# A change to a kernel

A Trainium2 kernel in raw Bass. Each change is traced through the code before it is run; then its result is given, and at the end why.

## The inputs

From the reference program:

~~~python
kernel_name = 'mk_cond_resid_d1_seqx_r8_9592f3'
_drawn_inputs = setup_inputs
def setup_inputs(seed: int=0):
    np.random.seed(seed)
    _w = jnp.asarray
    def _rec_inputs():
        import jax
        import jax.numpy as jnp
        _rk = jax.random.key(seed)
        x = -0.000125 + 0.9999 * jax.random.normal(jax.random.fold_in(_rk, 1), (64, 32, 512), jnp.float32)
        _lenS = 32 - jax.random.randint(jax.random.fold_in(_rk, 7), (64,), 0, max(1, 32 // 4) + 1, jnp.int32)
        _lenS2 = 32 - jax.random.randint(jax.random.fold_in(_rk, 8), (64,), 0, max(1, 32 // 4) + 1, jnp.int32)
        itok_B_0_7 = jax.random.randint(jax.random.fold_in(_rk, 11), (64,), 0, 8, jnp.int32)
        return (x, itok_B_0_7)
    x, itok_B_0_7 = _rec_inputs()
    def _L0_cond_setup():
        import jax, jax.numpy as jnp
        import numpy as np
        TOP_K = 2
        LANG_BIAS = 5.0
        SCALING = 32.0 / 16.0
        LANGUAGE_PAD_ID = -1
        key = jax.random.key(seed)
        ks = jax.random.split(key, 6)
        B, T, D, O, E, R = (4, 256, 512, 512, 8, 16)
        x = jax.random.normal(ks[0], (B, T, D), dtype=jnp.float32)
        language_ids = jax.random.randint(ks[1], (B,), 0, E).astype(jnp.int64)
        W = jax.random.normal(ks[2], (O, D), dtype=jnp.float32) * (1.0 / np.sqrt(D))
        Wr = jax.random.normal(ks[3], (E, D), dtype=jnp.float32) * (1.0 / np.sqrt(D))
        A = jax.random.normal(ks[4], (E, R, D), dtype=jnp.float32) * (1.0 / np.sqrt(D))
        Bm = jax.random.normal(ks[5], (O, R), dtype=jnp.float32) * 0.0
        Bm = jnp.broadcast_to(Bm, (E, O, R)) + jax.random.normal(ks[5], (E, O, R), dtype=jnp.float32) * 0.02
        return {'x': x, 'language_ids': language_ids, 'W': W, 'Wr': Wr, 'A': A, 'B': Bm}
    _L0_cond_all = _L0_cond_setup()
    _L0_cond_in = {k: v for k, v in _L0_cond_all.items() if k in ('W', 'Wr', 'A', 'B')}
    del _L0_cond_all
    return {'x': x, 'itok_B_0_7': itok_B_0_7, 'L0_cond_W': _L0_cond_in['W'], 'L0_cond_Wr': _L0_cond_in['Wr'], 'L0_cond_A': _L0_cond_in['A'], 'L0_cond_B': _L0_cond_in['B']}
def setup_inputs(seed=0):
    import zlib
    import numpy as np
    out = dict(_drawn_inputs(seed))
    spreads = {}
    factors = {'L0_cond_Wr': 5.002}
    for name, (base, spread) in spreads.items():
        noise = np.random.default_rng([zlib.crc32(name.encode()), seed]).standard_normal(out[name].shape)
        drawn = base * np.exp(spread * noise) if base else spread * noise
        out[name] = jnp.asarray(drawn.astype(out[name].dtype))
    for name, factor in factors.items():
        out[name] = (out[name] * factor).astype(out[name].dtype)
    return out
~~~

## The kernel

This version passes the check below.

~~~python
import concourse.bass as bass
from concourse import mybir
from contextlib import ExitStack
FP32 = mybir.dt.float32
FP32R = mybir.dt.float32r
BF16 = mybir.dt.bfloat16
I32 = mybir.dt.int32
U32 = mybir.dt.uint32
ALU = mybir.AluOpType
ACT = mybir.ActivationFunctionType
P = 128
SEQS, SEQ_LEN, D = 64, 32, 512
O = 512
E, R = 8, 16
TOKENS = SEQS * SEQ_LEN
TILES = TOKENS // P
KC = D // P
BANK = 512
ER = E * R
BASE = O // 2
REST = O - BASE
HEADS = REST + ER + E
SLOTS = 4
BATCH = 3
SQUARE = 32
PAIRS = 6
X_LOADS = {3: (6, 3), 5: (9, 3), 7: (12, 4)}
LANG_BIAS = 5.0
SCALING = 2.0
WARM_UP = 7
WIDTH = HEADS + BASE
FIRST = (0, 1)
FIRST_X = len(FIRST) * P
IDS = 4
MOVED = range(1, 14)
LAG = 3
def cond_resid_program(nc: bass.Bass, first: bass.AP, xT: bass.AP, x: bass.AP,
                       b: bass.AP, gh_blocks: bass.AP, out: bass.AP):
    ctx = ExitStack()
    with ctx:
        def sb(name, shape, dt=FP32):
            return ctx.enter_context(nc.sbuf_tensor(name, shape, dt))
        def ps(name):
            return ctx.enter_context(nc.psum_tensor(name, [P, BANK], FP32))
        def sem(name):
            return ctx.enter_context(nc.semaphore(name))
        first_sb = sb("first_sb", [P, KC, FIRST_X + IDS + WIDTH])
        xT_sb = sb("xT_sb", [P, TILES - len(FIRST), KC * P])
        x_sb = sb("x_sb", [P, TILES, D])
        out_sb = sb("out_sb", [P, TILES, O])
        w_hi = sb("w_hi", [P, KC, WIDTH], FP32R)
        w_lo = sb("w_lo", [P, KC, WIDTH], FP32R)
        b_sb = sb("b_sb", [ER, O])
        b_hi = sb("b_hi", [ER, O], FP32R)
        b_lo = sb("b_lo", [ER, O], FP32R)
        expert = sb("expert", [P, E], I32)
        bias = sb("bias", [P, E])
        ident = sb("ident", [P, P])
        x_hi = sb("x_hi", [P, SLOTS, KC * P], FP32R)
        x_lo = sb("x_lo", [P, SLOTS, KC * P], FP32R)
        gh = [sb(f"gh{s}", [P, ER]) for s in range(SLOTS)]
        blocks = [sb(f"blocks{s}", [P, ER]) for s in range(SLOTS)]
        ghT = [sb(f"ghT{s}", [ER, P]) for s in range(SLOTS)]
        ghT_hi = [sb(f"ghT_hi{s}", [ER, P], FP32R) for s in range(SLOTS)]
        ghT_lo = [sb(f"ghT_lo{s}", [ER, P], FP32R) for s in range(SLOTS)]
        logits = sb("logits", [P, E])
        top = sb("top", [P, E])
        top_at = sb("top_at", [P, E], U32)
        top_atf = sb("top_atf", [P, 2])
        e2 = sb("e2", [P, 1])
        den = sb("den", [P, 1])
        rden = sb("rden", [P, 1])
        second = sb("second", [P, E])
        gate = sb("gate", [P, E])
        base_ps = [ps(f"base_ps{s}") for s in range(SLOTS)]
        heads_ps = [ps(f"heads_ps{s}") for s in range(SLOTS)]
        ghT_ps = {0: base_ps[3][:, BASE:BASE + P]}
        for t in range(MOVED[-1] + 1, TILES):
            ghT_ps[t] = base_ps[(t + 1) % SLOTS][:, BASE:BASE + P]
        x_landed = sem("x_landed")
        xT_third = sem("xT_third")
        xT_group = sem("xT_group")
        x_first = [sem(f"x_first{i}") for i in range(2)]
        x_group = sem("x_group")
        wh_landed = sem("wh_landed")
        wb_landed = sem("wb_landed")
        wb1_landed = sem("wb1_landed")
        chunk_landed = [sem(f"chunk_landed{k}") for k in range(1, KC)]
        b_landed = sem("b_landed")
        out_stored = sem("out_stored")
        ident_zeroed = sem("ident_zeroed")
        ident_made = sem("ident_made")
        expert_made = sem("expert_made")
        bias_made = sem("bias_made")
        wh_hi_made = sem("wh_hi_made")
        w_hi_made = sem("w_hi_made")
        w_lo_made = sem("w_lo_made")
        b_hi_made = sem("b_hi_made")
        b_lo_made = sem("b_lo_made")
        chunk_hi_made = sem("chunk_hi_made")
        chunk_lo_made = sem("chunk_lo_made")
        x_hi_made = sem("x_hi_made")
        x_lo_made = sem("x_lo_made")
        heads_done = sem("heads_done")
        base_done = sem("base_done")
        logits_made = sem("logits_made")
        top_made = sem("top_made")
        top_at_made = sem("top_at_made")
        top_atf_made = sem("top_atf_made")
        e2_made = sem("e2_made")
        den_made = sem("den_made")
        rden_made = sem("rden_made")
        second_made = sem("second_made")
        gate_made = sem("gate_made")
        gh_made = sem("gh_made")
        transposed = sem("transposed")
        blocks_made = sem("blocks_made")
        blocks_stored = sem("blocks_stored")
        ghT_landed = [sem(f"ghT_landed{i}") for i in range(2)]
        tail_hi_made = sem("tail_hi_made")
        tail_lo_made = sem("tail_lo_made")
        ghT_hi_made = sem("ghT_hi_made")
        ghT_lo_made = sem("ghT_lo_made")
        lora_heads_done = sem("lora_heads_done")
        lora_base_done = sem("lora_base_done")
        heads_read = sem("heads_read")
        out_made = sem("out_made")
        heads_cols, base_cols, all_cols = slice(0, HEADS), slice(HEADS, WIDTH), slice(0, WIDTH)
        chunks = [slice(k * P, (k + 1) * P) for k in range(KC)]
        first_x = [first_sb[:, k, 0:FIRST_X].rearrange("p (t c) -> p t c", c=P) for k in range(KC)]
        ids_at = FIRST_X
        ids_sb = first_sb[:, 0, ids_at:ids_at + 1].bitcast(I32)
        w_sb = first_sb[:, :, FIRST_X + IDS:]
        w = first[:, :, FIRST_X + IDS:]
        block = ctx.enter_context(nc.Block())
        @block.sync
        def _(sp):
            def load(dst, src, t, n, landed):
                sp.dma_start(dst[:, bass.ds(t, n), :], src[:, bass.ds(t, n), :]).then_inc(landed, 16)
            def store(t, n):
                sp.dma_start(out[:, bass.ds(t, n), :], out_sb[:, bass.ds(t, n), :]).then_inc(out_stored, 16)
            def load_xT(t, n, landed):
                load(xT_sb, xT, t - len(FIRST), n, landed)
            def blocks_out(t):
                sp.wait_ge(blocks_made, t - MOVED[0] + 1)
                sp.dma_start(gh_blocks[t], blocks[t % SLOTS][:, :]).then_inc(blocks_stored, 16)
            def ghT_in(t):
                sp.wait_ge(blocks_stored, 16 * (t - MOVED[0] + 1))
                sp.dma_start(ghT[t % SLOTS][:, :].rearrange("p (i c) -> p i c", c=SQUARE),
                              gh_blocks[t].rearrange("(i r) (j c) -> (r j) i c", r=SQUARE,
                                                     c=SQUARE)).then_inc(ghT_landed[t % 2], 16)
            sp.dma_start(first_sb[:, 0, 0:FIRST_X + IDS], first[:, 0, 0:FIRST_X + IDS]).then_inc(x_landed, 16)
            sp.dma_start(w_sb[:, 0, base_cols], w[:, 0, base_cols]).then_inc(wb_landed, 16)
            sp.dma_start(w_sb[:, 1, base_cols], w[:, 1, base_cols]).then_inc(wb1_landed, 16)
            for k in range(2, KC):
                sp.dma_start(first_sb[:, k, :], first[:, k, :]).then_inc(chunk_landed[k - 1], 16)
            load_xT(2, 1, xT_third)
            sp.dma_start(b_sb[:, :], b).then_inc(b_landed, 16)
            load_xT(3, BATCH, xT_group)
            load(x_sb, x, 0, BATCH, x_first[0])
            load(x_sb, x, BATCH, BATCH, x_first[1])
            for t in MOVED:
                blocks_out(t)
                if t % 2 == 0 and PAIRS + t - 2 < TILES:
                    sp.wait_ge(xT_group, 16 * (t // 2))
                    load_xT(PAIRS + t - 2, 2, xT_group)
                elif t in X_LOADS:
                    at, n = X_LOADS[t]
                    if at > X_LOADS[LAG][0]:
                        sp.wait_ge(x_group, 16 * ((t - LAG) // 2))
                    load(x_sb, x, at, n, x_group)
                ghT_in(t)
                if t >= LAG:
                    sp.wait_ge(out_made, t - LAG + 1)
                    store(t - LAG, 1)
            for t in range(MOVED[-1] - LAG + 1, TILES - 2):
                sp.wait_ge(out_made, t + 1)
                store(t, 1)
            for t in range(TILES - 2, TILES):
                sp.wait_ge(heads_read, t + 1)
                sp.dma_start(out[:, t, BASE:O], out_sb[:, t, BASE:O]).then_inc(out_stored, 16)
                sp.wait_ge(out_made, t + 1)
                sp.dma_start(out[:, t, 0:BASE], out_sb[:, t, 0:BASE]).then_inc(out_stored, 16)
            sp.wait_ge(out_stored, 16 * (TILES - 2 + 4))
        @block.gpsimd
        def _(pool):
            nc.gpsimd.memset(ident[:, :], 0.0).then_inc(ident_zeroed, 1)
            nc.gpsimd.iota(expert[:, :], pattern=[[1, E]], base=0, channel_multiplier=0).then_inc(expert_made, 1)
            pool.wait_ge(ident_zeroed, 1)
            nc.gpsimd.affine_select(out=ident[:, :], in_=ident[:, :], compare_op=ALU.not_equal, fill=1.0, base=0,
                                    pattern=[[-1, P]], channel_multiplier=1).then_inc(ident_made, 1)
            def x_lower(t, s):
                pool.wait_ge(x_hi_made, t - 1)
                nc.gpsimd.tensor_tensor(x_lo[:, s, :], xT_sb[:, t - len(FIRST), :], x_hi[:, s, :].bitcast(FP32),
                                        ALU.subtract).then_inc(x_lo_made, 1)
            def chunk_lower(k, tiles):
                nc.gpsimd.tensor_tensor(x_lo[:, tiles, chunks[k]], first_x[k][:, tiles, :],
                                        x_hi[:, tiles, chunks[k]].bitcast(FP32), ALU.subtract).then_inc(chunk_lo_made, 1)
            for k in range(KC):
                pool.wait_ge(chunk_hi_made, k + 1)
                if k == 1:
                    chunk_lower(k, slice(0, 1))
                    chunk_lower(k, slice(1, 2))
                else:
                    chunk_lower(k, slice(0, 2))
            pool.wait_ge(b_lo_made, 1)
            x_lower(2, 2)
            x_lower(3, 3)
            with pool.Fori(0, TILES // SLOTS - 1) as g:
                for j in range(SLOTS, 2 * SLOTS):
                    x_lower(SLOTS * g + j, j % SLOTS)
        @block.scalar
        def _(act):
            def chunk_upper(k):
                nc.scalar.activation(x_hi[:, 0:2, chunks[k]], first_x[k], ACT.Copy).then_inc(chunk_hi_made, 1)
            def w_upper(k, cols):
                nc.scalar.activation(w_hi[:, k, cols], w_sb[:, k, cols], ACT.Copy).then_inc(w_hi_made, 1)
            def x_upper(t):
                s = t % SLOTS
                if t < 3:
                    act.wait_ge(xT_third, 16)
                elif t < PAIRS:
                    act.wait_ge(xT_group, 16)
                else:
                    act.wait_ge(xT_group, 16 * ((t - PAIRS) // 2 + 2))
                if t >= SLOTS:
                    act.wait_ge(base_done, t - SLOTS + 1)
                nc.scalar.activation(x_hi[:, s, :], xT_sb[:, t - len(FIRST), :], ACT.Copy).then_inc(x_hi_made, 1)
            def ghT_upper(t):
                s = t % SLOTS
                if t in MOVED:
                    act.wait_ge(ghT_landed[t % 2], 16 * ((t - MOVED[0]) // 2 + 1))
                    nc.scalar.activation(ghT_hi[s][:, :], ghT[s][:, :], ACT.Copy).then_inc(ghT_hi_made, 1)
                elif t < MOVED[0]:
                    act.wait_ge(transposed, t + 1)
                    nc.scalar.activation(ghT_hi[s][:, :], ghT_ps[t], ACT.Copy).then_inc(ghT_hi_made, 1)
                else:
                    act.wait_ge(transposed, t - len(MOVED) + 1)
                    nc.scalar.activation(ghT_hi[s][:, :], ghT_ps[t], ACT.Copy).then_inc(tail_hi_made, 1)
            def exponential(t):
                act.wait_ge(top_made, t + 1)
                nc.scalar.activation(e2[:, :], top[:, 0:1], ACT.Exp, scale=-1.0,
                                     bias=top[:, 1:2]).then_inc(e2_made, 1)
            act.dma_start(w_sb[:, 0, heads_cols], w[:, 0, heads_cols]).then_inc(wh_landed, 16)
            act.dma_start(first_sb[:, 1, 0:FIRST_X + IDS + HEADS],
                          first[:, 1, 0:FIRST_X + IDS + HEADS]).then_inc(chunk_landed[0], 16)
            act.wait_ge(x_landed, 16)
            chunk_upper(0)
            act.wait_ge(wb_landed, 16)
            w_upper(0, base_cols)
            for k in range(1, KC):
                act.wait_ge(chunk_landed[k - 1], 16)
                chunk_upper(k)
                if k == 1:
                    act.wait_ge(wb1_landed, 16)
                    w_upper(k, base_cols)
                else:
                    w_upper(k, all_cols)
            x_upper(2)
            act.wait_ge(b_landed, 16)
            nc.scalar.activation(b_hi[:, :], b_sb[:, :], ACT.Copy).then_inc(b_hi_made, 1)
            x_upper(3)
            exponential(0)
            exponential(1)
            ghT_upper(0)
            exponential(2)
            t0, t1, t2 = range(TILES - 3, TILES)
            for t in range(LAG, t0):
                if t > LAG:
                    ghT_upper(t - LAG)
                x_upper(t + 1)
                exponential(t)
            x_upper(t1)
            ghT_upper(t0 - 3)
            exponential(t0)
            ghT_upper(t0 - 2)
            x_upper(t2)
            ghT_upper(t0 - 1)
            exponential(t1)
            exponential(t2)
            ghT_upper(t0)
            ghT_upper(t1)
            ghT_upper(t2)
        @block.vector
        def _(dve):
            def ghT_lower(t):
                s = t % SLOTS
                if t in MOVED:
                    dve.wait_ge(ghT_hi_made, t + 1)
                    nc.vector.tensor_tensor(ghT_lo[s][:, :], ghT[s][:, :], ghT_hi[s][:, :].bitcast(FP32),
                                            ALU.subtract).then_inc(ghT_lo_made, 1)
                elif t < MOVED[0]:
                    dve.wait_ge(ghT_hi_made, t + 1)
                    nc.vector.tensor_tensor(ghT_lo[s][:, :], ghT_ps[t], ghT_hi[s][:, :].bitcast(FP32),
                                            ALU.subtract).then_inc(ghT_lo_made, 1)
                else:
                    dve.wait_ge(tail_hi_made, t - MOVED[-1])
                    nc.vector.tensor_tensor(ghT_lo[s][:, :], ghT_ps[t], ghT_hi[s][:, :].bitcast(FP32),
                                            ALU.subtract).then_inc(tail_lo_made, 1)
            def in_blocks(t, s):
                dve.wait_ge(gh_made, t + 1)
                nc.vector.transpose(blocks[s][:, :].rearrange("p (j c) -> p j c", c=SQUARE),
                                    gh[s][:, :].rearrange("p (r j) -> p j r", r=SQUARE)).then_inc(blocks_made, 1)
            def best_two(t):
                s = t % SLOTS
                dve.wait_ge(heads_done, t + 1)
                nc.vector.tensor_tensor(logits[:, :], heads_ps[s][:, HEADS - E:HEADS], bias[:, :],
                                        ALU.add).then_inc(logits_made, 1)
                dve.wait_ge(bias_made, 1)
                dve.wait_ge(logits_made, t + 1)
                nc.vector.max(top[:, :], logits[:, :]).then_inc(top_made, 1)
                dve.wait_ge(bias_made, 1)
                dve.wait_ge(top_made, t + 1)
                nc.vector.max_index(top_at[:, :], top[:, :], logits[:, :]).then_inc(top_at_made, 1)
                dve.wait_ge(top_at_made, t + 1)
                nc.vector.tensor_copy(top_atf[:, :], top_at[:, 0:2]).then_inc(top_atf_made, 1)
                dve.wait_ge(e2_made, t + 1)
                nc.vector.tensor_scalar(den[:, :], e2[:, :], 1.0, 1.0 / SCALING, ALU.add, ALU.mult).then_inc(den_made, 1)
            def gates(t):
                dve.wait_ge(top_atf_made, t + 1)
                nc.vector.tensor_scalar(second[:, :], expert[:, :], top_atf[:, 1:2], e2[:, :],
                                        ALU.is_equal, ALU.mult).then_inc(second_made, 1)
                dve.wait_ge(den_made, t + 1)
                nc.vector.reciprocal(rden[:, :], den[:, :]).then_inc(rden_made, 1)
                dve.wait_ge(second_made, t + 1)
                nc.vector.scalar_tensor_tensor(gate[:, :], expert[:, :], top_atf[:, 0:1], second[:, :],
                                               ALU.is_equal, ALU.add).then_inc(gate_made, 1)
            def gated(t):
                s = t % SLOTS
                dve.wait_ge(rden_made, t + 1)
                dve.wait_ge(gate_made, t + 1)
                nc.vector.scalar_tensor_tensor(
                    gh[s][:, :].rearrange("p (e r) -> p e r", r=R),
                    heads_ps[s][:, REST:REST + ER].rearrange("p (e r) -> p e r", r=R), rden[:, :],
                    gate[:, :].rearrange("p (e a) -> p e a", a=1).to_broadcast([P, E, R]),
                    ALU.mult, ALU.mult).then_inc(gh_made, 1)
            def out_rest(t):
                s = t % SLOTS
                dve.wait_ge(lora_heads_done, t + 1)
                if t < 2 * BATCH:
                    dve.wait_ge(x_first[t // BATCH], 16)
                else:
                    dve.wait_ge(x_group, 16 * min(t // BATCH - 1, len(X_LOADS)))
                nc.vector.tensor_tensor(out_sb[:, t, BASE:O], heads_ps[s][:, 0:REST], x_sb[:, t, BASE:O],
                                        ALU.add).then_inc(heads_read, 1)
            def out_base(t):
                s = t % SLOTS
                dve.wait_ge(lora_base_done, t + 1)
                nc.vector.tensor_tensor(out_sb[:, t, 0:BASE], base_ps[s][:, 0:BASE], x_sb[:, t, 0:BASE],
                                        ALU.add).then_inc(out_made, 1)
            def w_lower(k, cols):
                nc.vector.tensor_tensor(w_lo[:, k, cols], w_sb[:, k, cols], w_hi[:, k, cols].bitcast(FP32),
                                        ALU.subtract).then_inc(w_lo_made, 1)
            def heads_upper(k):
                nc.vector.tensor_copy(w_hi[:, k, heads_cols], w_sb[:, k, heads_cols]).then_inc(wh_hi_made, 1)
            dve.wait_ge(wh_landed, 16)
            heads_upper(0)
            dve.wait_ge(wh_hi_made, 1)
            w_lower(0, heads_cols)
            dve.wait_ge(w_hi_made, 1)
            w_lower(0, base_cols)
            dve.wait_ge(expert_made, 1)
            dve.wait_ge(x_landed, 16)
            nc.vector.tensor_scalar(bias[:, :], expert[:, :], ids_sb, LANG_BIAS, ALU.is_equal,
                                    ALU.mult).then_inc(bias_made, 1)
            dve.wait_ge(chunk_landed[0], 16)
            heads_upper(1)
            dve.wait_ge(wh_hi_made, 2)
            w_lower(1, heads_cols)
            dve.wait_ge(w_hi_made, 2)
            w_lower(1, base_cols)
            for k in range(2, KC):
                dve.wait_ge(w_hi_made, k + 1)
                w_lower(k, heads_cols)
                w_lower(k, base_cols)
            dve.wait_ge(b_hi_made, 1)
            nc.vector.tensor_tensor(b_lo[:, :], b_sb[:, :], b_hi[:, :].bitcast(FP32),
                                    ALU.subtract).then_inc(b_lo_made, 1)
            best_two(0)
            gates(0)
            gated(0)
            best_two(1)
            gates(1)
            gated(1)
            in_blocks(1, 1)
            ghT_lower(0)
            best_two(2)
            gates(2)
            gated(2)
            out_rest(0)
            in_blocks(2, 2)
            best_two(3)
            out_base(0)
            ghT_lower(1)
            gates(3)
            out_rest(1)
            gated(3)
            in_blocks(3, 3)
            best_two(4)
            out_base(1)
            ghT_lower(2)
            gates(4)
            gated(4)
            in_blocks(4, 0)
            t0, t1, t2 = range(TILES - 3, TILES)
            for t in range(LAG + 2, t0 - 1):
                if t > LAG + 2:
                    ghT_lower(t - LAG)
                out_rest(t - LAG)
                best_two(t)
                gates(t)
                gated(t)
                out_base(t - LAG)
                in_blocks(t, t % SLOTS)
            ghT_lower(t0 - 4)
            best_two(t0 - 1)
            out_rest(t0 - 4)
            gates(t0 - 1)
            gated(t0 - 1)
            in_blocks(t0 - 1, (t0 - 1) % SLOTS)
            out_base(t0 - 4)
            ghT_lower(t0 - 3)
            best_two(t0)
            ghT_lower(t0 - 2)
            out_rest(t0 - 3)
            gates(t0)
            gated(t0)
            in_blocks(t0, t0 % SLOTS)
            out_base(t0 - 3)
            out_rest(t0 - 2)
            out_base(t0 - 2)
            ghT_lower(t0 - 1)
            best_two(t1)
            gates(t1)
            gated(t1)
            out_rest(t0 - 1)
            out_base(t0 - 1)
            best_two(t2)
            ghT_lower(t0)
            ghT_lower(t1)
            gates(t2)
            gated(t2)
            out_rest(t0)
            out_base(t0)
            out_rest(t1)
            ghT_lower(t2)
            out_base(t1)
            out_rest(t2)
            out_base(t2)
        @block.tensor
        def _(pe):
            def product(dst, s, cols, k, n, last_n=2):
                xs = x_lo if n == 2 else x_hi
                ws = w_lo if n == 1 else w_hi
                return nc.tensor.matmul(dst, xs[:, s, chunks[k]], ws[:, k, cols],
                                        start=(k == 0 and n == 0), stop=(k == KC - 1 and n == last_n))
            def heads_product(s, k, n, last_n=2):
                return product(heads_ps[s][:, 0:HEADS], s, heads_cols, k, n, last_n)
            def base_product(s, k, n):
                return product(base_ps[s][:, 0:BASE], s, base_cols, k, n)
            def heads(s, ks):
                for k in ks:
                    for n in range(3):
                        last = heads_product(s, k, n)
                return last
            def base(s, ks):
                for k in ks:
                    for n in range(3):
                        last = base_product(s, k, n)
                return last
            def transpose(t):
                pe.wait_ge(gh_made, t + 1)
                nc.tensor.transpose(ghT_ps[t], gh[t % SLOTS][:, :], ident[:, :]).then_inc(transposed, 1)
            def lora(t, s, upper, lower, heads_done_only=False):
                halves = ((heads_ps[s][:, 0:REST], slice(BASE, O), lora_heads_done),
                          (base_ps[s][:, 0:BASE], slice(0, BASE), lora_base_done))
                pe.wait_ge(*upper)
                for bs in (b_hi, b_lo):
                    for dst, cols, _ in halves:
                        nc.tensor.matmul(dst, ghT_hi[s][:, :], bs[:, cols], start=False, stop=False,
                                         skip_group_check=True)
                pe.wait_ge(*lower)
                for dst, cols, done in halves:
                    last = nc.tensor.matmul(dst, ghT_lo[s][:, :], b_hi[:, cols], start=False, stop=True,
                                            skip_group_check=True)
                    if done is lora_heads_done or not heads_done_only:
                        last.then_inc(done, 1)
            def lora_of(t, s):
                lora(t, s, (ghT_hi_made, t + 1), (ghT_lo_made, t + 1))
            def lora_of_tail(t, heads_done_only=False):
                lora(t, t % SLOTS, (tail_hi_made, t - MOVED[-1]), (tail_lo_made, t - MOVED[-1]), heads_done_only)
            def heads_ready(t):
                pe.wait_ge(x_hi_made, t - 1)
                pe.wait_ge(x_lo_made, t - 1)
                if not (isinstance(t, int) and t < SLOTS):
                    pe.wait_ge(heads_read, t - SLOTS + 1)
            def base_ready(t):
                if not (isinstance(t, int) and t < SLOTS):
                    pe.wait_ge(out_made, t - SLOTS + 1)
            def step(t, j):
                s = j % SLOTS
                heads_ready(t)
                heads(s, range(KC)).then_inc(heads_done, 1)
                lora_of(t - LAG, (j - LAG) % SLOTS)
                base_ready(t)
                base(s, range(KC)).then_inc(base_done, 1)
            ones = nc.const_aps.tensor(1.0, [P, P], BF16)
            ones_moving = nc.const_aps.tensor(1.0, [P, BANK], BF16)
            def warm(times):
                for _ in range(times):
                    nc.tensor.matmul(base_ps[SLOTS - 1][:, :], ones, ones_moving, start=True, stop=True)
            warm(WARM_UP)
            pe.wait_ge(x_landed, 16)
            pe.wait_ge(wh_landed, 16)
            nc.tensor.matmul(heads_ps[0][:, 0:HEADS], first_x[0][:, 0, :], w_sb[:, 0, heads_cols],
                             start=True, stop=False)
            pe.wait_ge(chunk_hi_made, 1)
            pe.wait_ge(wh_hi_made, 1)
            heads_product(1, 0, 0)
            pe.wait_ge(w_hi_made, 1)
            for t in FIRST:
                base_product(t, 0, 0)
            pe.wait_ge(chunk_lo_made, 1)
            for t in FIRST:
                base_product(t, 0, 2)
            heads_product(1, 0, 2)
            pe.wait_ge(w_lo_made, 1)
            heads_product(1, 0, 1)
            pe.wait_ge(w_lo_made, 2)
            for t in FIRST:
                base_product(t, 0, 1)
            for k in range(1, KC):
                pe.wait_ge(chunk_hi_made, k + 1)
                if k == 1:
                    pe.wait_ge(wh_hi_made, 2)
                else:
                    pe.wait_ge(w_hi_made, k + 1)
                for t in FIRST:
                    heads_product(t, k, 0)
                if k == 1:
                    pe.wait_ge(w_hi_made, 2)
                for t in FIRST:
                    base_product(t, k, 0)
                if k == 1:
                    for t in FIRST:
                        pe.wait_ge(chunk_lo_made, t + 2)
                        heads_product(t, 1, 2)
                        base_product(t, 1, 2)
                else:
                    pe.wait_ge(chunk_lo_made, k + 2)
                    for t in FIRST:
                        heads_product(t, k, 2, last_n=1)
                    if k < KC - 1:
                        for t in FIRST:
                            base_product(t, k, 2)
                pe.wait_ge(w_lo_made, 2 * k + 1)
                for t in FIRST:
                    last = heads_product(t, k, 1, last_n=1)
                    if k == KC - 1:
                        last.then_inc(heads_done, 1)
                pe.wait_ge(w_lo_made, 2 * k + 2)
                for t in FIRST:
                    base_product(t, k, 1)
                    if k == KC - 1:
                        base_product(t, k, 2).then_inc(base_done, 1)
            pe.wait_ge(x_hi_made, 1)
            for k in range(KC):
                for n in range(2):
                    heads_product(2, k, n)
            pe.wait_ge(x_lo_made, 1)
            heads_product(2, 0, 2)
            for k in range(1, KC):
                last = heads_product(2, k, 2)
            last.then_inc(heads_done, 1)
            base(2, range(KC)).then_inc(base_done, 1)
            pe.wait_ge(ident_made, 1)
            transpose(0)
            pe.wait_ge(b_lo_made, 1)
            step(3, 3 + SLOTS)
            step(4, 4)
            with pe.Fori(0, 2) as g:
                for j in range(5, 5 + SLOTS):
                    step(SLOTS * g + j, j)
            t0, t1, t2 = range(TILES - 3, TILES)
            s0, s1, s2 = t0 % SLOTS, t1 % SLOTS, t2 % SLOTS
            step(t0, s0 + SLOTS)
            lora_of(t0 - 2, (t0 - 2) % SLOTS)
            heads_ready(t1)
            heads(s1, range(KC)).then_inc(heads_done, 1)
            lora_of(t0 - 1, (t0 - 1) % SLOTS)
            heads_ready(t2)
            heads(s2, range(KC)).then_inc(heads_done, 1)
            pe.wait_ge(out_made, t2 - SLOTS + 1)
            transpose(t1)
            base(s1, range(KC)).then_inc(base_done, 1)
            lora_of(t0, s0)
            pe.wait_ge(tail_lo_made, 1)
            base(s2, (0,))
            lora_of_tail(t1)
            pe.wait_ge(out_made, t2 - SLOTS + 2)
            transpose(t2)
            base(s2, (1, 2))
            lora_of_tail(t2, heads_done_only=True)
            base(s2, (3,)).then_inc(lora_base_done, 1)
def kernel(x, itok_B_0_7, L0_cond_W, L0_cond_Wr, L0_cond_A, L0_cond_B):
    import numpy as np
    import concourse.bacc as bacc
    from concourse.bass_utils import run_bass_kernel_spmd
    x, W, Wr, A, B = (np.asarray(a) for a in (x, L0_cond_W, L0_cond_Wr, L0_cond_A, L0_cond_B))
    tokens = x.reshape(P, TILES, KC, P)
    weights = np.concatenate([W[BASE:], A.reshape(ER, D), Wr, W[:BASE]]).reshape(WIDTH, KC, P).transpose(2, 1, 0)
    xT = tokens.transpose(3, 1, 2, 0)
    ahead = len(FIRST)
    first_x = xT[:, :ahead].transpose(0, 2, 1, 3).reshape(P, KC, FIRST_X)
    ids = np.asarray(itok_B_0_7).astype(np.int32).reshape(SEQS).repeat(P // SEQS).view(np.float32)
    ids = np.broadcast_to(ids.reshape(P, 1, 1), (P, KC, IDS))
    arrays = {
        "in_first": np.concatenate([first_x, ids, weights], axis=2),
        "in_xT": np.ascontiguousarray(xT[:, ahead:]).reshape(P, TILES - ahead, KC * P),
        "in_x": np.ascontiguousarray(tokens).reshape(P, TILES, D),
        "in_b": np.ascontiguousarray(B.transpose(0, 2, 1)).reshape(ER, O),
    }
    nc = bacc.Bacc("TRN2", target_bir_lowering=False, num_devices=1)
    args = [nc.dram_tensor(name, a.shape, mybir.dt.from_np(a.dtype), kind="ExternalInput").ap()
            for name, a in arrays.items()]
    args.append(nc.dram_tensor("gh_blocks", (TILES, P, ER), FP32, kind="Internal").ap())
    args.append(nc.dram_tensor("out", (P, TILES, O), FP32, kind="ExternalOutput").ap())
    cond_resid_program(nc, *args)
    r = run_bass_kernel_spmd(nc, [arrays], core_ids=[0])
    return r.results[0]["out"].reshape(SEQS, SEQ_LEN, O)
~~~

## The check

Each version is built for the chip and then run in the instruction-level simulator with its race detector on. The run must end, and the outputs must be finite and agree with the reference within bounds. A version can fail by a data race, a semaphore race, a deadlock, NaN or inf, wrong values, a read of memory that it has not written, or a refusal by the build. The simulator fills memory that was never written with NaN and refuses most reads of bytes that still belong to an earlier tile.

## Change 1, to the kernel above

~~~diff
--- before.py
+++ after.py
@@ -24,6 +24,7 @@
 BATCH = 3
 SQUARE = 32
 PAIRS = 6
+PLACED = range(4, 15)
 X_LOADS = {3: (6, 3), 5: (9, 3), 7: (12, 4)}
 LANG_BIAS = 5.0
 SCALING = 2.0
@@ -125,6 +126,8 @@
         lora_base_done = sem("lora_base_done")
         heads_read = sem("heads_read")
         out_made = sem("out_made")
+        x_placed = sem("x_placed")
+        out_copied = sem("out_copied")
         heads_cols, base_cols, all_cols = slice(0, HEADS), slice(HEADS, WIDTH), slice(0, WIDTH)
         chunks = [slice(k * P, (k + 1) * P) for k in range(KC)]
         first_x = [first_sb[:, k, 0:FIRST_X].rearrange("p (t c) -> p t c", c=P) for k in range(KC)]
@@ -139,6 +142,11 @@
                 sp.dma_start(dst[:, bass.ds(t, n), :], src[:, bass.ds(t, n), :]).then_inc(landed, 16)
             def store(t, n):
                 sp.dma_start(out[:, bass.ds(t, n), :], out_sb[:, bass.ds(t, n), :]).then_inc(out_stored, 16)
+            def base_out(t):
+                if t in PLACED:
+                    sp.wait_ge(out_copied, t - PLACED[0] + 1)
+                else:
+                    sp.wait_ge(out_made, t + 1 if t < PLACED[0] else t - len(PLACED) + 1)
             def load_xT(t, n, landed):
                 load(xT_sb, xT, t - len(FIRST), n, landed)
             def blocks_out(t):
@@ -171,15 +179,17 @@
                     load(x_sb, x, at, n, x_group)
                 ghT_in(t)
                 if t >= LAG:
-                    sp.wait_ge(out_made, t - LAG + 1)
+                    sp.wait_ge(heads_read, t - LAG + 1)
+                    base_out(t - LAG)
                     store(t - LAG, 1)
             for t in range(MOVED[-1] - LAG + 1, TILES - 2):
-                sp.wait_ge(out_made, t + 1)
+                sp.wait_ge(heads_read, t + 1)
+                base_out(t)
                 store(t, 1)
             for t in range(TILES - 2, TILES):
                 sp.wait_ge(heads_read, t + 1)
                 sp.dma_start(out[:, t, BASE:O], out_sb[:, t, BASE:O]).then_inc(out_stored, 16)
-                sp.wait_ge(out_made, t + 1)
+                base_out(t)
                 sp.dma_start(out[:, t, 0:BASE], out_sb[:, t, 0:BASE]).then_inc(out_stored, 16)
             sp.wait_ge(out_stored, 16 * (TILES - 2 + 4))
         @block.gpsimd
@@ -226,6 +236,21 @@
                 if t >= SLOTS:
                     act.wait_ge(base_done, t - SLOTS + 1)
                 nc.scalar.activation(x_hi[:, s, :], xT_sb[:, t - len(FIRST), :], ACT.Copy).then_inc(x_hi_made, 1)
+            def place_x(t):
+                s = t % SLOTS
+                if t < 2 * BATCH:
+                    act.wait_ge(x_first[t // BATCH], 16)
+                else:
+                    act.wait_ge(x_group, 16 * min(t // BATCH - 1, len(X_LOADS)))
+                if t - SLOTS < PLACED[0]:
+                    act.wait_ge(out_made, t - SLOTS + 1)
+                else:
+                    act.wait_ge(out_copied, t - SLOTS - PLACED[0] + 1)
+                nc.scalar.activation(base_ps[s][:, 0:BASE], x_sb[:, t, 0:BASE], ACT.Copy).then_inc(x_placed, 1)
+            def copy_base(t):
+                act.wait_ge(lora_base_done, t + 1)
+                nc.scalar.activation(out_sb[:, t, 0:BASE], base_ps[t % SLOTS][:, 0:BASE],
+                                     ACT.Copy).then_inc(out_copied, 1)
             def ghT_upper(t):
                 s = t % SLOTS
                 if t in MOVED:
@@ -264,23 +289,38 @@
             exponential(1)
             ghT_upper(0)
             exponential(2)
+            x_upper(4)
+            ghT_upper(1)
+            x_upper(5)
+            exponential(3)
+            place_x(4)
+            place_x(5)
+            ghT_upper(2)
+            exponential(4)
+            x_upper(6)
             t0, t1, t2 = range(TILES - 3, TILES)
-            for t in range(LAG, t0):
-                if t > LAG:
-                    ghT_upper(t - LAG)
-                x_upper(t + 1)
+            for t in range(5, t0):
+                if t - LAG in PLACED:
+                    copy_base(t - LAG)
+                place_x(t + 1)
                 exponential(t)
-            x_upper(t1)
-            ghT_upper(t0 - 3)
+                x_upper(t + 2)
+                ghT_upper(t - LAG + 1)
+            ghT_upper(t0 - 2)
+            copy_base(t0 - 3)
+            place_x(t1)
             exponential(t0)
-            ghT_upper(t0 - 2)
             x_upper(t2)
+            copy_base(t0 - 2)
             ghT_upper(t0 - 1)
             exponential(t1)
+            copy_base(t0 - 1)
             exponential(t2)
             ghT_upper(t0)
             ghT_upper(t1)
+            copy_base(t0)
             ghT_upper(t2)
+            copy_base(t1)
         @block.vector
         def _(dve):
             def ghT_lower(t):
@@ -407,10 +447,11 @@
                 if t > LAG + 2:
                     ghT_lower(t - LAG)
                 out_rest(t - LAG)
+                if t - LAG not in PLACED:
+                    out_base(t - LAG)
                 best_two(t)
                 gates(t)
                 gated(t)
-                out_base(t - LAG)
                 in_blocks(t, t % SLOTS)
             ghT_lower(t0 - 4)
             best_two(t0 - 1)
@@ -418,7 +459,6 @@
             gates(t0 - 1)
             gated(t0 - 1)
             in_blocks(t0 - 1, (t0 - 1) % SLOTS)
-            out_base(t0 - 4)
             ghT_lower(t0 - 3)
             best_two(t0)
             ghT_lower(t0 - 2)
@@ -426,25 +466,20 @@
             gates(t0)
             gated(t0)
             in_blocks(t0, t0 % SLOTS)
-            out_base(t0 - 3)
             out_rest(t0 - 2)
-            out_base(t0 - 2)
             ghT_lower(t0 - 1)
             best_two(t1)
             gates(t1)
             gated(t1)
             out_rest(t0 - 1)
-            out_base(t0 - 1)
             best_two(t2)
             ghT_lower(t0)
             ghT_lower(t1)
             gates(t2)
             gated(t2)
             out_rest(t0)
-            out_base(t0)
             out_rest(t1)
             ghT_lower(t2)
-            out_base(t1)
             out_rest(t2)
             out_base(t2)
         @block.tensor
@@ -467,6 +502,13 @@
                 for k in ks:
                     for n in range(3):
                         last = base_product(s, k, n)
+                return last
+            def base_onto_x(s, ks):
+                for k in ks:
+                    for n in range(3):
+                        last = nc.tensor.matmul(base_ps[s][:, 0:BASE], (x_lo if n == 2 else x_hi)[:, s, chunks[k]],
+                                                (w_lo if n == 1 else w_hi)[:, k, base_cols], start=False,
+                                                stop=(k == KC - 1 and n == 2), skip_group_check=True)
                 return last
             def transpose(t):
                 pe.wait_ge(gh_made, t + 1)
@@ -494,16 +536,16 @@
                 pe.wait_ge(x_lo_made, t - 1)
                 if not (isinstance(t, int) and t < SLOTS):
                     pe.wait_ge(heads_read, t - SLOTS + 1)
-            def base_ready(t):
-                if not (isinstance(t, int) and t < SLOTS):
-                    pe.wait_ge(out_made, t - SLOTS + 1)
             def step(t, j):
                 s = j % SLOTS
                 heads_ready(t)
                 heads(s, range(KC)).then_inc(heads_done, 1)
                 lora_of(t - LAG, (j - LAG) % SLOTS)
-                base_ready(t)
-                base(s, range(KC)).then_inc(base_done, 1)
+                if isinstance(t, int) and t < PLACED[0]:
+                    base(s, range(KC)).then_inc(base_done, 1)
+                else:
+                    pe.wait_ge(x_placed, t - PLACED[0] + 1)
+                    base_onto_x(s, range(KC)).then_inc(base_done, 1)
             ones = nc.const_aps.tensor(1.0, [P, P], BF16)
             ones_moving = nc.const_aps.tensor(1.0, [P, BANK], BF16)
             def warm(times):
@@ -590,14 +632,15 @@
             lora_of(t0 - 1, (t0 - 1) % SLOTS)
             heads_ready(t2)
             heads(s2, range(KC)).then_inc(heads_done, 1)
-            pe.wait_ge(out_made, t2 - SLOTS + 1)
+            pe.wait_ge(out_copied, t2 - SLOTS - PLACED[0] + 1)
             transpose(t1)
-            base(s1, range(KC)).then_inc(base_done, 1)
+            pe.wait_ge(x_placed, t1 - PLACED[0] + 1)
+            base_onto_x(s1, range(KC)).then_inc(base_done, 1)
             lora_of(t0, s0)
             pe.wait_ge(tail_lo_made, 1)
             base(s2, (0,))
             lora_of_tail(t1)
-            pe.wait_ge(out_made, t2 - SLOTS + 2)
+            pe.wait_ge(out_copied, t2 - SLOTS + 1 - PLACED[0] + 1)
             transpose(t2)
             base(s2, (1, 2))
             lora_of_tail(t2, heads_done_only=True)
~~~

### Trace

1. The diff, hunk by hunk.
- `PLACED = range(4, 15)`: tiles 4 to 14.
- New semaphores `x_placed`, `out_copied`.
- Sync: `base_out(t)`, and stores wait on `heads_read` plus either `out_copied` or `out_made`.
- Scalar: `place_x` writes `base_ps[s][:, 0:BASE]` from `x_sb`; `copy_base` reads that bank into `out_sb[:, t, 0:BASE]`.
- Scalar schedule: a new prologue from `x_upper(4)`, a loop over 5..12, a new tail.
- Vector loop: `out_base` moves ahead of `best_two`, only for tiles outside `PLACED`; the tail drops `out_base` for tiles 9 to 14.
- Tensor: `base_onto_x` with `start=False`; `base_ready` removed; `step` waits on `x_placed`; the two tail transposes wait on `out_copied`.

2. `out_made` count. Vector now calls `out_base` for 0 and 1 in its prologue, for 2 and 3 in the loop (t = 5, 6), and for 15 at the end: 5 increments. `base_out` asks t + 1 for t < 4 and 15 − 11 + 1 = 5 for tile 15. These agree. `out_copied`: loop t = 7..12 copies 4..9, then 10, 11, 12, 13, 14 follow: 11 increments, and `t - PLACED[0] + 1` for tile 14 is 11. `x_placed`: 4, 5, then 6..13 in the loop, then 14: 11, matching `t1 - PLACED[0] + 1`.

3. Do matmuls with `start=False` add onto the Scalar-written x, or overwrite it? The Trainium skill's PSUM page says ScalarE writes leave the written-bits alone, and that a matmul without the first flag adds where the bit is set. Columns 0:256 of banks 0, 1, 2 get their bits from the `start=True` products of tiles 0, 1, 2. Bank 3 takes `transpose(0)` at columns 256:384 before `base(3)`, whose first product starts anew and sets 0:256 again. Later transposes go to bank 3 (tile 14) and bank 0 (tile 15). Tile 15 uses `base(s2, (0,))` with a start, and bank 0 has no base user after tile 12. The bits therefore hold; values close.

4. Legality: a Scalar copy from fp32 SBUF to fp32 PSUM is a 4-byte write, allowed by that page. `copy_base` reads PSUM on Scalar, also allowed. No SBUF or PSUM tensor is added.

5. Does `place_x(t)` read `x_sb` after it lands? Tiles 4 and 5 wait on `x_first[1]`; 6..8 on `x_group` 16; 9..11 on 32; 12..14 on 48, as `X_LOADS` delivers. Does it overwrite a live bank? Tile 4 waits `out_made` 1, tile 7 waits 4, tile 8 waits `out_copied` 1, tile 14 waits 7, so each follows the drain of tile t − 4. Data order closes.

6. Slots of `ghT_hi`. `ghT_upper(u)` in the loop follows `x_upper(u + 4)`, which waits `base_done` u + 1; `lora(u - 4)` was issued in step u − 1 and matmuls complete in order. Near the end, `ghT_upper(11)` follows `x_upper(14)` (`base_done` 11, tile 10, after `lora(7)`), and `ghT_upper(13)` follows `copy_base(12)`. Closed.

7. Tail transposes. `transpose(14)` waits `out_copied` 15 − 4 − 4 + 1 = 8, so tile 11 has left bank 3. `transpose(15)` waits 9, so tile 12 has left bank 0. Closed for data and banks.

8. Progress, Scalar prologue after `exponential(2)`: `x_upper(4)`, `ghT_upper(1)`, `x_upper(5)`, `exponential(3)`, `place_x(4)`, `place_x(5)`, `ghT_upper(2)`, `exponential(4)`, `x_upper(6)`. Vector's prologue is not in any hunk: the first Vector hunk begins inside the loop at `if t > LAG + 2:`. Its order stays `best_two(3)`, `out_base(0)`, `ghT_lower(1)`, `gates(3)`, `out_rest(1)`, `gated(3)`, `in_blocks(3)`, `best_two(4)`, `out_base(1)`, `ghT_lower(2)`.

9. Run both streams.
- `best_two(3)` needs `e2_made` 4. `exponential(3)` sits ahead of both placements; `ghT_upper(1)` ahead of it needs only the blocks of tile 1, already made by `in_blocks(1, 1)`, and `x_upper(5)` needs `base_done` 2, met by the first tiles. It proceeds.
- `out_base(0)` needs `lora_base_done` 1, from `step(3)`. It raises `out_made` to 1.
- `place_x(4)` waits `out_made` 4 − 4 + 1 = 1 and passes; `x_placed` is 1.
- `out_rest(1)` needs `lora_heads_done` 2, from `step(4)`: heads of tile 4, then `lora_of(1)`, before the `x_placed` wait. It passes.

10. Can `place_x(5)` pass? Its line is `act.wait_ge(out_made, t - SLOTS + 1)`, 5 − 4 + 1 = 2. The second increment comes only from `out_base(1)`. On Vector that stands after `best_two(4)`, which contains `dve.wait_ge(e2_made, t + 1)`, that is `e2_made` ≥ 5. Increments of `e2_made` come only from `exponential`, and calls 0 to 3 give 4. The fifth is `exponential(4)`, which stands after `place_x(5)` on Scalar.

11. So Scalar waits at `place_x(5)` for `out_base(1)`, while Vector waits inside `best_two(4)` for `exponential(4)` behind it. Could either wait be passed over? Each engine takes its own stream in order and the Trainium skill calls both queues strict FIFO. No other engine increments `out_made` or `e2_made`. The cycle has no exit.

12. Was the cycle there before? Scalar formerly had no `out_made` wait at all; its loop reached `exponential(4)` after `ghT_upper(1)` and `x_upper(5)`, so `best_two(4)` could finish ahead of `out_base(1)`. The new wait creates the cycle.

13. Later places: the Vector loop does move `out_base(2)` and `out_base(3)` ahead of `best_two(5)` and `best_two(6)`, which suits `place_x(6)` before `exponential(5)`. The prologue pair for tile 1 lacks that order. Tensor would stop soon too, at the base of tile 5, for want of `x_placed` 2.

14. Weighing: the values, bits, banks and counts traced above close. The Scalar–Vector cycle is met on every schedule, before any tile past 4 can finish, and no earlier race or bad read was found. The forecast is a deadlock between `place_x(5)` and `best_two(4)`.

Verdict before the run: it deadlocks (chance of passing: 3 in 100).

### Result

The version deadlocked.

~~~text
DeadlockException: Deadlock detected!
simulate(): machine quiescent with 49 timeline(s) still parked — deadlock:
  core 0 I-1118: parked on SemWait { wait: SyncWait { sync_type: semaphore, id: 146, ant_name: Some("ghT_hi_made"), wait_mode: sem_ge_reg, wait_value: None, wait_reg: Some("PE_tmp_1115") }, receive_overhead_ns: 29 }
  core 0 I-1137: pa
~~~

## Trying a fix

Steps 10 and 11 found this fault. The message parks Tensor's `I-1118` on `ghT_hi_made` through a register, likely `lora_of(2)` in the first `Fori` pass, since `ghT_upper(2)` stands behind `place_x(5)`. The message is cut after `I-1137`. `out_base(1)` must precede `best_two(4)`.

~~~diff
--- before.py
+++ after.py
@@ -437,6 +437,6 @@
             gated(3)
             in_blocks(3, 3)
+            out_base(1)
             best_two(4)
-            out_base(1)
             ghT_lower(2)
             gates(4)
~~~

`out_base(1)` needs only `lora_base_done` 2 from `step(4)`, whose inputs precede both stuck waits, so `place_x(5)` passes and `exponential(4)` can serve `best_two(4)`. The two swapped calls share no written data, and all counts stay. The loop and tail, followed to tile 15, show no second cycle. What remains is a race or written-bit fault that the early stop hid; the bank and slot orders appear closed, so passing is likely. Chance of passing: 90 in 100.

The patched version passed the check.

The pass confirms that the Scalar–Vector cycle is gone and that the simulator finds no fault behind it; the patched version was not run on a chip. The swap cures the fault and keeps all of the change. It gives up starting `best_two(4)` before tile 1's base half is complete. "`out_base(1)` must precede `best_two(4)`" is too strong: `place_x(5)` could instead move behind `exponential(4)`.

## Why change 1 failed

The deciding rule is in the code's waits, together with the Trainium skill's statement that the ScalarE and VectorE queues are strict FIFO: a wait holds back everything queued behind it. The original kernel has the same Vector order, but its Scalar stream had no wait on `out_made`, so `exponential(4)` could run. A chip would hang too (not run).

The trace in hindsight. Steps 8 to 11 decided it.

Step 13 is false in "at the base of tile 5, for want of `x_placed` 2". In `step(5)` the heads run (`x_hi_made` 4, `x_lo_made` 4 and `heads_read` 2 are met), and then `lora_of(2)` waits for `ghT_hi_made` >= 3 with only 2 made. Tensor parks there, before the `x_placed` wait.

The counts in steps 2, 5, 6 and 7 hold on recount. The pass of the patched version settles the doubts of steps 3 to 7 in the simulator only.

To carry over. When a change adds to an in-order engine a wait on another engine's progress, trace both prologues as well as the loops. Check that the awaited increment does not stand, directly or through other engines, behind a wait for something queued later on the first engine.
